# A change to a kernel

A Trainium2 kernel in Tile. Each change is traced through the code before it is run; then its result is given, and at the end why.

## The reference

~~~python
import numpy as np
import jax
import jax.numpy as jnp
def _softmax(x, axis=-1):
    return jax.nn.softmax(x, axis=axis)
def _gelu(x):
    return jax.nn.gelu(x, approximate=True)
def _silu(x):
    return jax.nn.silu(x)
def _sigmoid(x):
    return jax.nn.sigmoid(x)
def _layernorm(x, axis=-1, eps=1e-5):
    m = jnp.mean(x, axis=axis, keepdims=True)
    v = jnp.var(x, axis=axis, keepdims=True)
    return (x - m) / jnp.sqrt(v + eps)
def _scatter_add(tgt, idx, src, axis=0):
    return tgt.at[idx].add(src)
def _segment_sum(src, seg, n):
    return jax.ops.segment_sum(src, seg, n)
kernel_name = 'mk_adj_preln_d2_adj_256_8bd7a6'
def setup_inputs(seed: int = 0):
    np.random.seed(seed)
    _w = jnp.asarray
    def _rec_inputs():
        import jax
        import jax.numpy as jnp
        _gk = jax.random.key(seed)
        x = -0.0002928 + 1 * jax.random.normal(jax.random.fold_in(_gk, 1), (16, 1024, 256), jnp.float32)
        _a = jax.random.bernoulli(jax.random.fold_in(_gk, 2), 0.00390625, (1024, 1024))
        _a = jnp.logical_or(_a, jnp.swapaxes(_a, -1, -2))
        _a = jnp.logical_or(_a, jnp.eye(1024, dtype=bool))
        _af = _a.astype(jnp.float32)
        _af = _af * jax.random.uniform(jax.random.fold_in(_gk, 3), (1024, 1024), jnp.float32, 0.05, 5.06092)
        adj = _af
        return x, adj
    x, adj = _rec_inputs()
    def _L0_gnn_setup():
        import jax, jax.numpy as jnp
        import numpy as np
        HEADS = 4
        key = jax.random.key(seed)
        k1, k2, k3 = jax.random.split(key, 3)
        B, N, C = (16, 1024, 256)
        x = jax.random.normal(k1, (B, N, C), dtype=jnp.float32)
        para = jnp.ones((1, C, 32, 32), dtype=jnp.float32)
        adj = jax.random.normal(k2, (N, N), dtype=jnp.float32)
        kv_w = jax.random.normal(k3, (C, 2 * C), dtype=jnp.float32) * 0.02
        return {'x': x, 'para': para, 'adj': adj, 'kv_w': kv_w}
    _L0_gnn_all = _L0_gnn_setup()
    _L0_gnn_in = {k: v for k, v in _L0_gnn_all.items() if k in ('para', 'kv_w', )}
    del _L0_gnn_all
    def _L1_gnn_setup():
        import jax, jax.numpy as jnp
        import numpy as np
        EPS = 1e-05
        def _batchnorm(x, gamma, beta):
            mu = jnp.mean(x, axis=0)
            var = jnp.var(x, axis=0)
            return (x - mu) * jax.lax.rsqrt(var + EPS) * gamma + beta
        key = jax.random.key(seed)
        ks = jax.random.split(key, 4)
        b, n, d, h, o = (32, 2048, 256, 512, 256)
        features = jax.random.normal(ks[0], (b, n, d), dtype=jnp.float32)
        A = jax.random.uniform(ks[1], (n, n), dtype=jnp.float32)
        lim1 = float(np.sqrt(6.0 / (d + h)))
        W1 = jax.random.uniform(ks[2], (h, d), minval=-lim1, maxval=lim1, dtype=jnp.float32)
        b1 = jnp.zeros((h,), jnp.float32)
        lim2 = float(np.sqrt(6.0 / (h + o)))
        W2 = jax.random.uniform(ks[3], (o, h), minval=-lim2, maxval=lim2, dtype=jnp.float32)
        b2 = jnp.zeros((o,), jnp.float32)
        g1 = jnp.ones((h,), jnp.float32)
        be1 = jnp.zeros((h,), jnp.float32)
        g2 = jnp.ones((o,), jnp.float32)
        be2 = jnp.zeros((o,), jnp.float32)
        return {'features': features, 'A': A, 'W1': W1, 'b1': b1, 'g1': g1, 'be1': be1, 'W2': W2, 'b2': b2, 'g2': g2, 'be2': be2}
    _L1_gnn_all = _L1_gnn_setup()
    _L1_gnn_in = {k: v for k, v in _L1_gnn_all.items() if k in ('W1', 'b1', 'g1', 'be1', 'W2', 'b2', 'g2', 'be2', )}
    del _L1_gnn_all
    return {
        "x": x,
        "adj": adj,
        "L0_gnn_para": _L0_gnn_in["para"],
        "L0_gnn_kv_w": _L0_gnn_in["kv_w"],
        "L1_gnn_W1": _L1_gnn_in["W1"],
        "L1_gnn_b1": _L1_gnn_in["b1"],
        "L1_gnn_g1": _L1_gnn_in["g1"],
        "L1_gnn_be1": _L1_gnn_in["be1"],
        "L1_gnn_W2": _L1_gnn_in["W2"],
        "L1_gnn_b2": _L1_gnn_in["b2"],
        "L1_gnn_g2": _L1_gnn_in["g2"],
        "L1_gnn_be2": _L1_gnn_in["be2"],
    }
def reference(x, adj, L0_gnn_para, L0_gnn_kv_w, L1_gnn_W1, L1_gnn_b1, L1_gnn_g1, L1_gnn_be1, L1_gnn_W2, L1_gnn_b2, L1_gnn_g2, L1_gnn_be2):
    import jax
    import jax.numpy as jnp
    def _L0_gnn_ref(x, para, adj, kv_w):
        import jax, jax.numpy as jnp
        import numpy as np
        HEADS = 4
        B, N, C = x.shape
        h = HEADS
        hd = C // h
        fea = jnp.transpose(x, (0, 2, 1))
        c_adj = jnp.mean(fea, axis=1)
        diff = c_adj[:, None, :] - c_adj[:, :, None]
        A = jnp.abs(jnp.abs(jax.nn.sigmoid(diff) - 0.5) - 0.5) * 2.0
        A_s = (A + jnp.transpose(A, (0, 2, 1))) * 0.5
        Wg = adj[None, :, :] * A_s
        g = jnp.einsum('bcn,bnm->bcm', fea, Wg)
        g = jax.nn.relu(g * para.reshape(1, C, N))
        q = jnp.transpose(g, (0, 2, 1)).reshape(B, N, h, hd).transpose(0, 2, 1, 3)
        kv = (x @ kv_w).reshape(B, N, 2, h, hd).transpose(2, 0, 3, 1, 4)
        k, v = (kv[0], kv[1])
        scale = (1.0 + 1e-06) / (np.sqrt(hd) + 1e-06)
        attn = jax.nn.softmax(jnp.einsum('bhnd,bhmd->bhnm', q, k) * scale, axis=-1)
        out = jnp.einsum('bhnm,bhmd->bhnd', attn, v)
        return out.transpose(0, 2, 1, 3).reshape(B, N, C)
    def _L1_gnn_ref(features, A, W1, b1, g1, be1, W2, b2, g2, be2):
        import jax, jax.numpy as jnp
        import numpy as np
        EPS = 1e-05
        def _batchnorm(x, gamma, beta):
            mu = jnp.mean(x, axis=0)
            var = jnp.var(x, axis=0)
            return (x - mu) * jax.lax.rsqrt(var + EPS) * gamma + beta
        b, n, d = features.shape
        A_norm = A + jnp.eye(n, dtype=A.dtype)
        deg = jnp.sum(A_norm, axis=0) + jnp.sum(A_norm, axis=1) - jnp.diagonal(A_norm)
        dinv = jax.lax.rsqrt(deg)
        A_hat = A_norm * dinv[:, None] * dinv[None, :]
        agg = jnp.einsum('nm,bmd->bnd', A_hat, features)
        x = agg.reshape(-1, d)
        h = jax.nn.relu(_batchnorm(x @ W1.T + b1, g1, be1))
        out = h @ W2.T + b2
        out = _batchnorm(out, g2, be2)
        return out.reshape(b, n, -1)
    h = jnp.maximum(_layernorm(x, axis=-1), 0.0)
    x = x + _L0_gnn_ref(h, L0_gnn_para, adj, L0_gnn_kv_w)
    h = jnp.maximum(_layernorm(x, axis=-1), 0.0)
    x = x + _L1_gnn_ref(h, adj, L1_gnn_W1, L1_gnn_b1, L1_gnn_g1, L1_gnn_be1, L1_gnn_W2, L1_gnn_b2, L1_gnn_g2, L1_gnn_be2)
    return x
~~~

## The kernel

This version passes the check below. Parts that the changes do not touch are left out, as marked.

~~~python
import math
from contextlib import ExitStack
import concourse.bass as bass
import concourse.tile as tile
from concourse import mybir
from concourse._compat import with_exitstack
from concourse.masks import make_identity
F32 = mybir.dt.float32
AF = mybir.ActivationFunctionType
ALU = mybir.AluOpType
AX = mybir.AxisListType
PSUM = bass.MemoryType.PSUM
DRAM = bass.MemoryType.DRAM
P = 128
HEADS = 4
EPS = 1e-5
@with_exitstack
def gnn_two_layers_kernel(
    ctx: ExitStack,
    tc: tile.TileContext,
    x: bass.AP,
    adj: bass.AP,
    adj_t: bass.AP,
    para: bass.AP,
    kv_w: bass.AP,
    w1_t: bass.AP,
    w2_t: bass.AP,
    vecs: bass.AP,
    out: bass.AP,
):
    nc = tc.nc
    B, N, C = x.shape
    H1 = w1_t.shape[1]
    NT = N // P
    CC = C // P
    HC = H1 // P
    HD = C // HEADS
    FB = 512
# ... lines 39 to 44 stand in the diff
    ident = const.tile([P, P], F32, name="ident")
    make_identity(nc, ident)
    neg_half = const.tile([P, NT], F32, name="neg_half")
    nc.gpsimd.memset(neg_half, -0.5)
    vec = const.tile([P, 18], F32, name="vec")
    nc.sync.dma_start(out=vec, in_=vecs)
    b1, g1, be1 = (vec[:, i * HC : (i + 1) * HC] for i in range(3))
    b2, g2, be2 = (vec[:, 3 * HC + i * CC : 3 * HC + (i + 1) * CC] for i in range(3))
    stats1 = const.tile([P, HC, B * NH, 6], F32, name="stats1")
# ... lines 54 to 120 stand in the diff
            rstd, shift, tmp = (sm[:, i, :] for i in range(3))
            for t in range(NT):
                nc.vector.bn_stats(st6[:, t, :], src[:, t, :])
                nc.vector.bn_aggr(mv[:, t, :], st6[:, t, :])
            rsqrt(rstd, mv[:, :, 1], EPS, tmp)
# ... lines 126 to 134 stand in the diff
                    src[:, t, :],
# ... lines 136 to 202 stand in the diff
                            kvw[:, k, j * P : (j + 1) * P],
                            ht[:, k, g * FB : (g + 1) * FB],
                            start=(k == 0),
# ... lines 206 to 215 stand in the diff
                        nc.tensor.matmul(
                            pv[:, j, :],
                            ht[:, k, t * P : (t + 1) * P],
                            kvw[:, k, C : 2 * C],
# ... lines 220 to 291 stand in the diff
                            h[:, t, k * P : (k + 1) * P],
                            aht[:, t, g * FB : (g + 1) * FB],
# ... lines 294 to 309 stand in the diff
                    y = p2.tile([P, FB], F32, tag="y", name=f"y_{i}_{j}")
# ... lines 311 to 347 stand in the diff
        io = st.enter_context(tc.tile_pool(name="io", bufs=3))
        ps = st.enter_context(tc.tile_pool(name="ps", bufs=4, space=PSUM))
        def affine(stats, gamma, beta, n, name):
            mv = wp.tile([P, n, 2], F32, name=f"mv_{name}")
            sm = wp.tile([P, 4, n], F32, name=f"sm_{name}")
            for j in range(n):
                nc.vector.bn_aggr(mv[:, j, :], stats[:, j].rearrange("p a s -> p (a s)"))
            s, sh, rstd, tmp = (sm[:, i, :] for i in range(4))
            rsqrt(rstd, mv[:, :, 1], EPS, tmp)
            nc.vector.tensor_mul(s, rstd, gamma)
            nc.vector.tensor_mul(sh, mv[:, :, 0], s)
            nc.vector.tensor_sub(sh, beta, sh)
            return s, sh
        w2 = wp.tile([P, HC, C], F32, name="w2")
        nc.sync.dma_start(out=w2, in_=w2_t.rearrange("(k p) c -> p k c", p=P))
        s1, sh1 = affine(stats1, g1, be1, HC, "1")
        y2 = [yp.tile([P, CC, N], F32, name=f"y2_{b}") for b in range(B)]
        for i in range(B * NH):
            b, g = divmod(i, NH)
            y = io.tile([P, HC, FB], F32, tag="yin", name=f"yin_{i}")
            nc.sync.dma_start(out=y, in_=y1_d[i])
            for j in range(HC):
                nc.scalar.activation(
                    y[:, j, :], y[:, j, :], AF.Relu, bias=sh1[:, j : j + 1], scale=s1[:, j : j + 1]
                )
            for k in range(CC):
                pz = ps.tile([P, FB], F32, tag="pz", name=f"pz_{i}_{k}")
                for j in range(HC):
                    nc.tensor.matmul(
                        pz,
                        w2[:, j, k * P : (k + 1) * P],
                        y[:, j, :],
                        start=(j == 0),
                        stop=(j == HC - 1),
                    )
                dst = y2[b][:, k, g * FB : (g + 1) * FB]
                nc.vector.tensor_scalar_add(dst, pz, b2[:, k : k + 1])
                nc.vector.bn_stats(stats2[:, k, i, :], dst)
        s2, sh2 = affine(stats2, g2, be2, CC, "2")
        for b in range(B):
            xo = io.tile([P, NT, C], F32, tag="xo", name=f"xo_{b}")
            nc.sync.dma_start(out=xo, in_=x1_d[b])
            for k in range(CC):
                nc.scalar.activation(
                    y2[b][:, k, :],
                    y2[b][:, k, :],
                    AF.Identity,
                    bias=sh2[:, k : k + 1],
                    scale=s2[:, k : k + 1],
                )
            for g in range(NT // 2):
                pt = ps.tile([P, 2, C], F32, tag="pz", name=f"pt_{b}_{g}")
                for j in range(2):
                    t = 2 * g + j
                    for k in range(CC):
                        nc.tensor.transpose(
                            pt[:, j, k * P : (k + 1) * P], y2[b][:, k, t * P : (t + 1) * P], ident
                        )
                dst = xo[:, 2 * g : 2 * g + 2, :]
                nc.vector.tensor_add(dst, pt, dst)
            nc.gpsimd.dma_start(out=out[b].rearrange("(t p) c -> p t c", p=P), in_=xo)
def kernel(**inputs):
    import numpy as _np
    import concourse.bacc as _bacc
    from concourse.bass_utils import run_bass_kernel_spmd as _run
    a = {k: _np.asarray(v) for k, v in inputs.items()}
    B, N, C = a["x"].shape
    def columns(v):
        return v.reshape(-1, P).T
    arrays = {
        "x": a["x"],
        "adj": a["adj"],
        "adj_t": a["adj"].T,
        "para": a["L0_gnn_para"].reshape(C, N),
        "kv_w": a["L0_gnn_kv_w"],
        "w1_t": a["L1_gnn_W1"].T,
        "w2_t": a["L1_gnn_W2"].T,
        "vecs": _np.concatenate(
            [columns(a["L1_gnn_" + n]) for n in ("b1", "g1", "be1", "b2", "g2", "be2")], axis=1
        ),
# ... lines 428 to 430 left out
    args = [
        nc.dram_tensor(k, v.shape, mybir.dt.from_np(v.dtype), kind="ExternalInput").ap()
        for k, v in arrays.items()
    ]
    args.append(nc.dram_tensor("out_0_dram", (B, N, C), F32, kind="ExternalOutput").ap())
# ... lines 436 to 439 left out
~~~

## The check

Each version is built for the chip and then run in the instruction-level simulator with its race detector on. The run must end, and the outputs must be finite and agree with the reference within bounds. A version can fail by a data race, a semaphore race, a deadlock, NaN or inf, wrong values, a read of memory that it has not written, or a refusal by the build. The simulator fills memory that was never written with NaN and refuses most reads of bytes that still belong to an earlier tile. Tile gives a tile its slot at its first write; tiles of one tag take their slots in the order in which the code first writes them, while other ready work may be reordered; a deadlock over slots is found when the kernel is built.

## Change 1, to the kernel above

~~~diff
--- before.py
+++ after.py
@@ -39,6 +39,8 @@
     NH = N // FB
     QW = 256
     NQ = N // QW
+    TH = NT // 2
+    NG = NT // 2
     SCALE = (1.0 + 1e-06) / (math.sqrt(HD) + 1e-06)
     const = ctx.enter_context(tc.tile_pool(name="const", bufs=1))
     dram = ctx.enter_context(tc.tile_pool(name="dram", bufs=1, space=DRAM))
@@ -54,67 +56,92 @@
     stats2 = const.tile([P, CC, B * NH, 6], F32, name="stats2")
     x1_d = [dram.tile([P, NT, C], F32, name=f"x1_d{b}") for b in range(B)]
     y1_d = [dram.tile([P, HC, FB], F32, name=f"y1_d{i}") for i in range(B * NH)]
+    UNITS = B * CC * NH
+    seen = const.tile([P, 2, UNITS], F32, name="seen")
+    ones = const.tile([P, HD], F32, name="ones")
+    nc.gpsimd.memset(ones, 1.0)
     def rsqrt(dst, src, add, tmp):
         nc.gpsimd.tensor_scalar_add(tmp, src, add)
         nc.gpsimd.tensor_tensor(dst, tmp, neg_half[:, : dst.shape[1]], op=ALU.pow)
-    with ExitStack() as st:
-        big = st.enter_context(tc.tile_pool(name="big", bufs=1))
-        p1 = st.enter_context(tc.tile_pool(name="p1", bufs=1))
-        p2 = st.enter_context(tc.tile_pool(name="p2", bufs=2))
-        p3 = st.enter_context(tc.tile_pool(name="p3", bufs=3))
-        ps_sc = st.enter_context(tc.tile_pool(name="ps_sc", bufs=2, space=PSUM))
-        ps_tp = st.enter_context(tc.tile_pool(name="ps_tp", bufs=2, space=PSUM))
-        ps_mm = st.enter_context(tc.tile_pool(name="ps_mm", bufs=2, space=PSUM))
-        xs, hs, qs, ks, vs = {}, {}, {}, {}, {}
+    def layers(shifted):
+        kind = "s" if shifted else "f"
+        st = ExitStack()
+        big = st.enter_context(tc.tile_pool(name=f"big_{kind}", bufs=1))
+        p1 = st.enter_context(tc.tile_pool(name=f"p1_{kind}", bufs=1))
+        p2 = st.enter_context(tc.tile_pool(name=f"p2_{kind}", bufs=2))
+        p3 = st.enter_context(tc.tile_pool(name=f"p3_{kind}", bufs=3))
+        p4 = st.enter_context(tc.tile_pool(name=f"p4_{kind}", bufs=4))
+        p5 = st.enter_context(tc.tile_pool(name=f"p5_{kind}", bufs=5))
+        ps_sc = st.enter_context(tc.tile_pool(name=f"ps_sc_{kind}", bufs=2, space=PSUM))
+        ps_o = st.enter_context(tc.tile_pool(name=f"ps_o_{kind}", bufs=1, space=PSUM))
+        ps_mm = st.enter_context(tc.tile_pool(name=f"ps_mm_{kind}", bufs=3, space=PSUM))
+        xs, hs, hts, ats, qs, ks, vs = {}, {}, {}, {}, {}, {}, {}
+        def bank(name):
+            return ps_mm.tile([P, FB], F32, tag="mm", name=name)
         def load_x(b):
-            xs[b] = p2.tile([P, NT, C], F32, tag="x", name=f"x_{b}")
+            xs[b] = p3.tile([P, NT, C], F32, tag="x", name=f"x_{b}")
             nc.sync.dma_start(out=xs[b], in_=x[b].rearrange("(t p) c -> p t c", p=P))
+        def load_adj(q, th, name):
+            t = p3.tile([P, TH, QW], F32, tag="adj", name=name)
+            nc.sync.dma_start(
+                out=t,
+                in_=adj[th * TH * P : (th + 1) * TH * P, q * QW : (q + 1) * QW].rearrange(
+                    "(t p) m -> p t m", p=P
+                ),
+            )
+            return t
         load_x(0)
-        adj_sb = big.tile([P, NT, N], F32, name="adj_sb")
-        nc.sync.dma_start(out=adj_sb, in_=adj.rearrange("(t p) m -> p t m", p=P))
         kvw = big.tile([P, CC, 2 * C], F32, name="kvw")
         nc.sync.dma_start(out=kvw, in_=kv_w.rearrange("(k p) j -> p k j", p=P))
         para_sb = big.tile([P, CC, N], F32, name="para_sb")
         nc.sync.dma_start(out=para_sb, in_=para.rearrange("(k p) n -> p k n", p=P))
+        w1 = big.tile([P, CC, H1], F32, name="w1")
         aht = big.tile([P, NT, N], F32, name="aht")
-        nc.sync.dma_start(out=aht, in_=adj_t.rearrange("(t p) n -> p t n", p=P))
-        w1 = big.tile([P, CC, H1], F32, name="w1")
-        nc.sync.dma_start(out=w1, in_=w1_t.rearrange("(k p) j -> p k j", p=P))
+        rows = big.tile([P, NQ, NT], F32, name="rows")
         def broadcast_row(dst, col, name):
             for g in range(NT // 4):
                 cb = p1.tile([P, 4, P], F32, tag="cb", name=f"cb_{name}_{g}")
                 nc.vector.tensor_copy(
                     cb, col[:, 4 * g : 4 * g + 4].unsqueeze(2).to_broadcast([P, 4, P])
                 )
-                pt = ps_tp.tile([P, FB], F32, tag="tp", name=f"cbp_{name}_{g}")
+                pt = bank(f"cbp_{name}_{g}")
                 for j in range(4):
                     nc.tensor.transpose(pt[:, j * P : (j + 1) * P], cb[:, j, :], ident)
                 nc.scalar.copy(dst[:, g * FB : (g + 1) * FB], pt)
-                yield
+                yield 0.5
         def graph():
+            nc.sync.dma_start(out=w1, in_=w1_t.rearrange("(k p) j -> p k j", p=P))
+            for t in range(NT):
+                nc.sync.dma_start(
+                    out=aht[:, t, :], in_=adj_t.rearrange("(t p) n -> p t n", p=P)[:, t, :]
+                )
             sm = big.tile([P, 6, NT], F32, name="deg")
             row, diag, col, deg, tmp, dinv = (sm[:, i, :] for i in range(6))
-            nc.vector.tensor_reduce(row, adj_sb, AX.X, ALU.add)
+            nc.vector.tensor_reduce(row, rows.rearrange("p q t -> p t q"), AX.X, ALU.add)
+            yield 0.5
             for t in range(NT):
                 blk = aht[:, t, t * P : (t + 1) * P]
                 nc.vector.tensor_add(blk, blk, ident)
                 db = p1.tile([P, P], F32, tag="cb", name=f"db_{t}")
                 nc.vector.tensor_mul(db, blk, ident)
                 nc.vector.tensor_reduce(diag[:, t : t + 1], db, AX.X, ALU.add)
-            yield
-            nc.vector.tensor_reduce(col, aht, AX.X, ALU.add)
+                nc.vector.tensor_reduce(col[:, t : t + 1], aht[:, t, :], AX.X, ALU.add)
+                yield 1.0
             nc.vector.tensor_add(deg, col, row)
             nc.vector.tensor_sub(deg, deg, diag)
             rsqrt(dinv, deg, 1.0, tmp)
-            yield
+            yield 2.0
             dbc = p1.tile([P, N], F32, tag="cbc", name="dbc")
             yield from broadcast_row(dbc, dinv, "deg")
             for t in range(NT):
                 nc.vector.scalar_tensor_tensor(
                     aht[:, t, :], aht[:, t, :], dinv[:, t : t + 1], dbc, op0=ALU.mult, op1=ALU.mult
                 )
-            yield
-        def norm_relu(src, tag, b, acc=None):
+                yield 1.0
+        csums = {}
+        def norm_relu(b, first):
+            tag = "a" if first else "b"
+            src = xs[b]
             st6 = p2.tile([P, NT, 6], F32, tag="st6", name=f"st6_{tag}_{b}")
             mv = p2.tile([P, NT, 2], F32, tag="mv", name=f"mv_{tag}_{b}")
             sm = p2.tile([P, 3, NT], F32, tag="lnsm", name=f"lnsm_{tag}_{b}")
@@ -126,9 +153,10 @@
             nc.vector.scalar_tensor_tensor(
                 shift, mv[:, :, 0], -1.0, rstd, op0=ALU.mult, op1=ALU.mult
             )
-            yield
+            if first:
+                csums[b] = p2.tile([P, NT], F32, tag="csum", name=f"csum_{b}")
             h = p1.tile([P, NT, C], F32, tag="h", name=f"h_{tag}_{b}")
-            hs[b] = h
+            hs[tag, b] = h
             for t in range(NT):
                 nc.scalar.activation(
                     h[:, t, :],
@@ -136,67 +164,69 @@
                     AF.Relu,
                     bias=shift[:, t : t + 1],
                     scale=rstd[:, t : t + 1],
-                    accum_out=None if acc is None else acc[:, t : t + 1],
+                    accum_out=csums[b][:, t : t + 1] if first else None,
                 )
-            yield
-        def pre(b):
-            csum = p2.tile([P, NT], F32, tag="csum", name=f"csum_{b}")
-            yield from norm_relu(xs[b], "a", b, csum)
-            h = hs[b]
+            yield 0.0
+        def queries(b):
+            h, csum = hs["a", b], csums[b]
             cbc = p1.tile([P, N], F32, tag="cbc", name=f"cbc_{b}")
             yield from broadcast_row(cbc, csum, f"c{b}")
-            def weights(q):
-                w = p2.tile([P, NT, QW], F32, tag="w", name=f"w_{b}_{q}")
-                for t in range(NT):
+            def weights(q, th):
+                a = load_adj(q, th, f"adj_{b}_{q}_{th}")
+                w = p3.tile([P, TH, QW], F32, tag="w", name=f"w_{b}_{q}_{th}")
+                if b == 0:
+                    nc.vector.tensor_reduce(
+                        rows[:, q, th * TH : (th + 1) * TH], a, AX.X, ALU.add
+                    )
+                for t in range(TH):
                     nc.scalar.activation(
                         w[:, t, :],
                         cbc[:, q * QW : (q + 1) * QW],
                         AF.Abs,
-                        bias=csum[:, t : t + 1],
+                        bias=csum[:, th * TH + t : th * TH + t + 1],
                         scale=-1.0,
                     )
                 nc.scalar.activation(w, w, AF.Tanh, scale=-0.5 / C)
-                nc.vector.scalar_tensor_tensor(
-                    w, w, 1.0, adj_sb[:, :, q * QW : (q + 1) * QW], op0=ALU.add, op1=ALU.mult
-                )
+                nc.vector.scalar_tensor_tensor(w, w, 1.0, a, op0=ALU.add, op1=ALU.mult)
                 return w
-            w_next = weights(0)
-            yield
+            ws = [weights(0, 0), weights(0, 1)]
             ht = p1.tile([P, CC, N], F32, tag="ht", name=f"ht_{b}")
+            hts[b] = ht
             for k in range(CC):
                 for g in range(NH):
-                    pt = ps_tp.tile([P, FB], F32, tag="tp", name=f"htp_{b}_{k}_{g}")
+                    pt = bank(f"htp_{b}_{k}_{g}")
                     for j in range(FB // P):
                         t = g * (FB // P) + j
                         nc.tensor.transpose(
                             pt[:, j * P : (j + 1) * P], h[:, t, k * P : (k + 1) * P], ident
                         )
                     nc.scalar.copy(ht[:, k, g * FB : (g + 1) * FB], pt)
-                    yield
-            qs[b] = [p3.tile([P, N], F32, tag="q", name=f"q_{b}_{k}") for k in range(CC)]
+                    yield 0.5
+            qs[b] = [p4.tile([P, N], F32, tag="q", name=f"q_{b}_{k}") for k in range(CC)]
             for q in range(NQ):
-                w = w_next
-                if q + 1 < NQ:
-                    w_next = weights(q + 1)
-                yield
+                now, ws = ws, []
                 for k in range(CC):
-                    pg = ps_mm.tile([P, FB], F32, tag="mm", name=f"pg_{b}_{q}_{k}")
+                    pg = bank(f"pg_{b}_{q}_{k}")
                     for t in range(NT):
                         nc.tensor.matmul(
                             pg[:, :QW],
                             h[:, t, k * P : (k + 1) * P],
-                            w[:, t, :],
+                            now[t // TH][:, t % TH, :],
                             start=(t == 0),
                             stop=(t == NT - 1),
                         )
                     dst = qs[b][k][:, q * QW : (q + 1) * QW]
                     nc.vector.tensor_mul(dst, pg[:, :QW], para_sb[:, k, q * QW : (q + 1) * QW])
                     nc.scalar.activation(dst, dst, AF.Relu, scale=SCALE)
-                    yield
+                    if q + 1 < NQ:
+                        ws.append(weights(q + 1, k))
+                    yield 3.5
+        def keys_values(b):
+            ht = hts[b]
             ks[b] = [p3.tile([P, N], F32, tag="k", name=f"k_{b}_{k}") for k in range(CC)]
             for j in range(CC):
                 for g in range(NH):
-                    pk = ps_mm.tile([P, FB], F32, tag="mm", name=f"pk_{b}_{j}_{g}")
+                    pk = bank(f"pk_{b}_{j}_{g}")
                     for k in range(CC):
                         nc.tensor.matmul(
                             pk,
@@ -206,10 +236,10 @@
                             stop=(k == CC - 1),
                         )
                     nc.scalar.copy(ks[b][j][:, g * FB : (g + 1) * FB], pk)
-                    yield
-            vs[b] = p2.tile([P, NT, C], F32, tag="v", name=f"v_{b}")
+                    yield 1.75
+            vs[b] = [p3.tile([P, NT, P], F32, tag="v", name=f"v_{b}_{k}") for k in range(CC)]
             for g in range(NT // 2):
-                pv = ps_mm.tile([P, 2, C], F32, tag="mm", name=f"pv_{b}_{g}")
+                pv = bank(f"pv_{b}_{g}").rearrange("p (j c) -> p j c", j=2)
                 for j in range(2):
                     t = 2 * g + j
                     for k in range(CC):
@@ -220,72 +250,18 @@
                             start=(k == 0),
                             stop=(k == CC - 1),
                         )
-                nc.vector.tensor_copy(vs[b][:, 2 * g : 2 * g + 2, :], pv)
-                yield
-        def scores(b, k, t):
-            sc = [
-                ps_sc.tile([P, N], F32, tag="sc", name=f"sc_{b}_{k}_{t}_{e}") for e in range(2)
-            ]
+                for k in range(CC):
+                    nc.vector.tensor_copy(
+                        vs[b][k][:, 2 * g : 2 * g + 2, :], pv[:, :, k * P : (k + 1) * P]
+                    )
+                yield 1.75
+        def aggregate(b):
+            h = hs["b", b]
+            at = p1.tile([P, NH, CC, FB], F32, tag="ht", name=f"at_{b}")
+            ats[b] = at
             for g in range(NH):
-                for e in range(2):
-                    r0 = e * HD
-                    nc.tensor.matmul(
-                        sc[e][:, g * FB : (g + 1) * FB],
-                        qs[b][k][r0 : r0 + HD, t * P : (t + 1) * P],
-                        ks[b][k][r0 : r0 + HD, g * FB : (g + 1) * FB],
-                        start=True,
-                        stop=True,
-                    )
-            made = []
-            for e in range(2):
-                sm = p3.tile([P, 3], F32, tag="smx", name=f"smx_{b}_{k}_{t}_{e}")
-                nc.vector.tensor_reduce(sm[:, 0:1], sc[e], AX.X, ALU.max, negate=True)
-                pr = p3.tile([P, N], F32, tag="p", name=f"p_{b}_{k}_{t}_{e}")
-                nc.scalar.activation(
-                    pr, sc[e], AF.Exp, bias=sm[:, 0:1], accum_out=sm[:, 1:2]
-                )
-                nc.vector.reciprocal(sm[:, 2:3], sm[:, 1:2])
-                made.append((pr, sm))
-            return made
-        def attend(b, hd, t, pr, sm):
-            pts = []
-            for g in range(NH):
-                tp = ps_tp.tile([P, FB], F32, tag="tp", name=f"tp_{b}_{hd}_{t}_{g}")
-                for j in range(FB // P):
-                    m = g * (FB // P) + j
-                    nc.tensor.transpose(
-                        tp[:, j * P : (j + 1) * P], pr[:, m * P : (m + 1) * P], ident
-                    )
-                pt = p3.tile([P, FB], F32, tag="pt", name=f"pt_{b}_{hd}_{t}_{g}")
-                if g % 2 == 0:
-                    nc.scalar.copy(pt, tp)
-                else:
-                    nc.vector.tensor_copy(pt, tp)
-                pts.append(pt)
-            po = ps_mm.tile([P, FB], F32, tag="mm", name=f"po_{b}_{hd}_{t}")
-            for m in range(NT):
-                g, j = divmod(m, FB // P)
-                nc.tensor.matmul(
-                    po[:, :HD],
-                    pts[g][:, j * P : (j + 1) * P],
-                    vs[b][:, m, hd * HD : (hd + 1) * HD],
-                    start=(m == 0),
-                    stop=(m == NT - 1),
-                )
-            dst = xs[b][:, t, hd * HD : (hd + 1) * HD]
-            nc.vector.scalar_tensor_tensor(
-                dst, po[:, :HD], sm[:, 2:3], dst, op0=ALU.mult, op1=ALU.add
-            )
-        def post(b, after_norm=None):
-            nc.gpsimd.dma_start(out=x1_d[b], in_=xs[b])
-            yield from norm_relu(xs[b], "b", b)
-            h = hs[b]
-            if after_norm is not None:
-                after_norm()
-            for g in range(NH):
-                at = p1.tile([P, CC, FB], F32, tag="at", name=f"at_{b}_{g}")
                 for k in range(CC):
-                    pa = ps_mm.tile([P, FB], F32, tag="mm", name=f"pa_{b}_{g}_{k}")
+                    pa = bank(f"pa_{b}_{g}_{k}")
                     for t in range(NT):
                         nc.tensor.matmul(
                             pa,
@@ -294,16 +270,21 @@
                             start=(t == 0),
                             stop=(t == NT - 1),
                         )
-                    nc.vector.tensor_copy(at[:, k, :], pa)
-                    yield
+                        if t % 4 == 3 and t + 1 < NT:
+                            yield 3.45
+                    nc.vector.tensor_copy(at[:, g, k, :], pa)
+                    yield 3.45
+        def hidden(b):
+            at = ats[b]
+            for g in range(NH):
                 i = b * NH + g
                 for j in range(HC):
-                    py = ps_mm.tile([P, FB], F32, tag="mm", name=f"py_{i}_{j}")
+                    py = bank(f"py_{i}_{j}")
                     for k in range(CC):
                         nc.tensor.matmul(
                             py,
                             w1[:, k, j * P : (j + 1) * P],
-                            at[:, k, :],
+                            at[:, g, k, :],
                             start=(k == 0),
                             stop=(k == CC - 1),
                         )
@@ -311,37 +292,223 @@
                     nc.scalar.activation(y, py, AF.Identity, bias=b1[:, j : j + 1])
                     nc.vector.bn_stats(stats1[:, j, i, :], y)
                     nc.gpsimd.dma_start(out=y1_d[i][:, j, :], in_=y)
-                    yield
+                    yield 1.75
+        def normed(b):
+            nc.gpsimd.dma_start(out=x1_d[b], in_=xs[b])
+            yield from norm_relu(b, False)
+        def load_and_norm(b):
+            load_x(b)
+            yield 0.0
+            yield from norm_relu(b, True)
         def background(b):
             if b == 0:
-                load_x(1)
                 yield from graph()
+            if b + 1 < B:
+                yield from queries(b + 1)
+            if b > 0:
+                yield from normed(b - 1)
+            if b + 1 < B:
+                yield from keys_values(b + 1)
+            if b > 0:
+                yield from aggregate(b - 1)
+            if b + 2 < B:
+                yield from load_and_norm(b + 2)
+            if b > 0:
+                yield from hidden(b - 1)
+        def run(*parts):
+            for part in parts:
+                for _ in part:
+                    pass
+        def shifted_attention(b):
+            for hd in range(HEADS):
+                k, e = divmod(hd, 2)
+                r = slice(e * HD, (e + 1) * HD)
+                for t in range(NT):
+                    name = f"{b}_{hd}_{t}"
+                    sc = ps_sc.tile([P, N], F32, tag="sc", name=f"sc_{name}")
+                    for g in range(NH):
+                        nc.tensor.matmul(
+                            sc[:, g * FB : (g + 1) * FB],
+                            qs[b][k][r, t * P : (t + 1) * P],
+                            ks[b][k][r, g * FB : (g + 1) * FB],
+                            start=True,
+                            stop=True,
+                        )
+                    sm = p2.tile([P, 3], F32, tag="smx", name=f"smx_{name}")
+                    nc.vector.tensor_reduce(sm[:, 0:1], sc, AX.X, ALU.max, negate=True)
+                    pr = p5.tile([P, N], F32, tag="p", name=f"p_{name}")
+                    nc.scalar.activation(
+                        pr, sc, AF.Exp, bias=sm[:, 0:1], accum_out=sm[:, 1:2]
+                    )
+                    nc.vector.reciprocal(sm[:, 2:3], sm[:, 1:2])
+                    pt = p5.tile([P, N], F32, tag="p", name=f"pt_{name}")
+                    for g in range(NH):
+                        tp = bank(f"tp_{name}_{g}")
+                        for j in range(FB // P):
+                            m = g * (FB // P) + j
+                            nc.tensor.transpose(
+                                tp[:, j * P : (j + 1) * P], pr[:, m * P : (m + 1) * P], ident
+                            )
+                        nc.scalar.copy(pt[:, g * FB : (g + 1) * FB], tp)
+                    po = bank(f"po_{name}")
+                    for m in range(NT):
+                        nc.tensor.matmul(
+                            po[:, :HD],
+                            pt[:, m * P : (m + 1) * P],
+                            vs[b][k][:, m, r],
+                            start=(m == 0),
+                            stop=(m == NT - 1),
+                        )
+                    dst = xs[b][:, t, hd * HD : (hd + 1) * HD]
+                    nc.vector.scalar_tensor_tensor(
+                        dst, po[:, :HD], sm[:, 2:3], dst, op0=ALU.mult, op1=ALU.add
+                    )
+        def scores(b, k, f, g):
+            made = []
+            for m in (2 * g, 2 * g + 1):
+                sc = ps_sc.tile([P, 2, FB], F32, tag="sc", name=f"sc_{b}_{k}_{f}_{m}")
+                for e in range(2):
+                    r = slice(e * HD, (e + 1) * HD)
+                    nc.tensor.matmul(
+                        sc[:, e, :],
+                        ks[b][k][r, m * P : (m + 1) * P],
+                        qs[b][k][r, f * FB : (f + 1) * FB],
+                        start=True,
+                        stop=True,
+                    )
+                pr = p5.tile([P, 2, FB], F32, tag="p", name=f"p_{b}_{k}_{f}_{m}")
+                nc.scalar.activation(pr, sc, AF.Exp)
+                made.append(pr)
+            return made
+        class Unit:
+            def __init__(self, b, k, f):
+                self.at = (b, k, f)
+                self.name = f"{b}_{k}_{f}"
+                self.acc = None
+            def add(self, pr):
+                if self.acc is None:
+                    self.acc = p1.tile([P, 2, FB], F32, tag="acc", name=f"acc_{self.name}")
+                    self.held = pr
+                elif self.held is not None:
+                    nc.vector.tensor_add(self.acc, self.held, pr)
+                    self.held = None
+                else:
+                    nc.vector.tensor_add(self.acc, self.acc, pr)
+            def values(self, g, prs):
+                b, k, f = self.at
+                if g == 0:
+                    self.o = ps_o.tile([P, FB], F32, tag="o", name=f"o_{self.name}")
+                for i, pr in enumerate(prs):
+                    m = 2 * g + i
+                    for e in range(2):
+                        r = slice(e * HD, (e + 1) * HD)
+                        nc.tensor.matmul(
+                            self.o[r, :],
+                            vs[b][k][:, m, r],
+                            pr[:, e, :],
+                            start=(m == 0),
+                            stop=(m == NT - 1),
+                        )
+                if g == NG - 1:
+                    self.os = p1.tile([P, FB], F32, tag="os", name=f"os_{self.name}")
+                    nc.scalar.copy(self.os, self.o)
+            def divide(self):
+                b, k, f = self.at
+                sums = bank(f"sums_{self.name}")
+                for e in range(2):
+                    r = slice(e * HD, (e + 1) * HD)
+                    nc.tensor.matmul(
+                        sums[r, :], ones, self.acc[:, e, :], start=True, stop=True
+                    )
+                inv = p1.tile([P, FB], F32, tag="inv", name=f"inv_{self.name}")
+                nc.vector.reciprocal(inv, sums)
+                nc.vector.tensor_mul(self.os, self.os, inv)
+                u = (b * CC + k) * NH + f
+                nc.vector.tensor_reduce(seen[:, 0, u : u + 1], inv, AX.X, ALU.max)
+                nc.vector.tensor_reduce(seen[:, 1, u : u + 1], inv, AX.X, ALU.min)
+            def finish(self):
+                b, k, f = self.at
+                pt = bank(f"ot_{self.name}")
+                for j in range(FB // P):
+                    nc.tensor.transpose(
+                        pt[:, j * P : (j + 1) * P], self.os[:, j * P : (j + 1) * P], ident
+                    )
+                dst = xs[b][:, f * (FB // P) : (f + 1) * (FB // P), k * P : (k + 1) * P]
+                nc.vector.tensor_add(dst, pt.rearrange("p (j c) -> p j c", c=P), dst)
+        def attention(first_step):
+            units = [Unit(b, k, f) for b in range(B) for k in range(CC) for f in range(NH)]
+            steps = [(u, g) for u in units for g in range(NG)]
+            per_graph = CC * NH * NG
+            before = None
+            bg, done = iter(()), 0.0
+            for s in range(len(steps) + 1):
+                ended = None
+                if before is not None:
+                    (unit, g), prs = before
+                    unit.values(g, prs)
+                    if g == NG - 1:
+                        unit.divide()
+                        ended = unit
+                if s == len(steps):
+                    ended.finish()
+                    break
+                unit, g = steps[s]
+                b = unit.at[0]
+                if s % per_graph == 0:
+                    run(bg)
+                    bg, done = background(b), 0.0
+                    total = (27.0 + 14.0 + 3.0) * (b + 1 < B) + (27.6 + 14.0) * (b > 0)
+                    total += 22.0 * (b == 0)
+                prs = scores(*unit.at, g)
+                due = total * (s % per_graph + 1) / per_graph
+                if ended is not None and b == B - 1:
+                    ended.finish()
+                    ended = None
+                adds = list(prs)
+                while done < due:
+                    cost = next(bg, None)
+                    if adds:
+                        unit.add(adds.pop(0))
+                    if cost is None:
+                        break
+                    done += cost
+                for pr in adds:
+                    unit.add(pr)
+                if ended is not None:
+                    ended.finish()
+                before = (steps[s], prs)
+            run(bg)
+        with st:
+            if shifted:
+                for b in range(B):
+                    if b == 0:
+                        run(norm_relu(0, True), queries(0), graph(), keys_values(0))
+                    else:
+                        run(load_and_norm(b), queries(b), keys_values(b))
+                    shifted_attention(b)
+                    run(normed(b), aggregate(b), hidden(b))
             else:
-                more = b + 1 < B
-                yield from post(b - 1, (lambda: load_x(b + 1)) if more else None)
-            if b + 1 < B:
-                yield from pre(b + 1)
-        for _ in pre(0):
-            pass
-        units = [(b, k, t) for b in range(B) for k in range(CC) for t in range(NT)]
-        per_graph = CC * NT
-        PIECES = 46
-        made = scores(*units[0])
-        bg = iter(())
-        for i, (b, k, t) in enumerate(units):
-            u = i % per_graph
-            if u == 0:
-                bg = background(b)
-            for _ in range((u + 1) * PIECES // per_graph - u * PIECES // per_graph):
-                next(bg, None)
-            if u == per_graph - 1:
-                for _ in bg:
-                    pass
-            attend(b, 2 * k, t, *made[0])
-            attend(b, 2 * k + 1, t, *made[1])
-            made = scores(*units[i + 1]) if i + 1 < len(units) else None
-        for _ in post(B - 1):
-            pass
+                with tc.manual_schedule(engines={mybir.EngineType.PE}):
+                    run(norm_relu(0, True), queries(0), keys_values(0), load_and_norm(1))
+                    attention(0)
+                    run(normed(B - 1), aggregate(B - 1), hidden(B - 1))
+    layers(False)
+    with ExitStack() as st:
+        fp = st.enter_context(tc.tile_pool(name="fp", bufs=1))
+        fps = st.enter_context(tc.tile_pool(name="fps", bufs=1, space=PSUM))
+        ext = fp.tile([P, 4], F32, name="ext")
+        nc.vector.tensor_reduce(ext[:, 0:1], seen[:, 0, :], AX.X, ALU.max)
+        nc.vector.tensor_reduce(ext[:, 1:2], seen[:, 1, :], AX.X, ALU.min)
+        nc.vector.tensor_scalar(ext[:, 0:1], ext[:, 0:1], 1e25, None, op0=ALU.is_le)
+        nc.vector.tensor_scalar(ext[:, 1:2], ext[:, 1:2], 1e-30, None, op0=ALU.is_ge)
+        nc.vector.tensor_mul(ext[:, 2:3], ext[:, 0:1], ext[:, 1:2])
+        good = fps.tile([P, 1], F32, name="good")
+        nc.tensor.matmul(good[0:1, :], ext[:, 2:3], ones[:, 0:1], start=True, stop=True)
+        bad = fp.tile([1, 1], mybir.dt.int32, name="bad")
+        nc.vector.tensor_scalar(bad, good[0:1, :], -1.0, float(P), op0=ALU.mult, op1=ALU.add)
+        again = nc.values_load(bad[0:1, 0:1], min_val=0, max_val=P)
+    with tc.If(again > 0):
+        layers(True)
     with ExitStack() as st:
         wp = st.enter_context(tc.tile_pool(name="wp", bufs=1))
         yp = st.enter_context(tc.tile_pool(name="yp", bufs=1))
~~~

### Trace

1. Hunks in order.
 - Constants: `TH`, `NG` = 4.
 - `const` gains `seen` [P,2,64] and `ones` [P,64]. The body becomes `layers(shifted)`, with pools per kind. `adj` streams in halves, with row sums into `rows`.
 - `graph`, `norm_relu`, `queries`, `keys_values`, `aggregate` and `hidden` are generators that yield costs. Tags are x, adj, w, k, v (3 slots), q (4), p (5), sc (2×2 banks), o (1 bank), mm (3 banks).
 - Attention is transposed: exp without a maximum, sums by a ones matmul, a PE order from `manual_schedule`, and a range test feeding `tc.If(again > 0)`.

2. Space. PSUM: sc is 4 KiB twice = 4 banks, o 1, mm 3, which is 8 of 8. `fps` opens after `with st:` has closed those pools.
 SBUF per partition: const about 6,000; big 4096+8192+4096+32768+128+192 = 49,472; p1 2048+4096+8192+8192+4096+2048+2048 = 30,720; p2 about 5,000; p3 3×(8192+4×4096) = 73,728; p4 16,384; p5 20,480. The total is about 201,800 bytes against about 212,990, so it fits by some 11 KB.

3. First writes. `rows[:, q, th * TH : ...]` is filled for q 0..3 and th 0,1 during `queries(0)`, which runs before `graph()` reads it on both paths. `w1` and `aht` are loaded in `graph()`, inside `background(0)`; `aggregate(0)` and `hidden(0)` come in `background(1)`. `seen` column `(b*CC+k)*NH+f` covers 0..63 before the reduction. `csums[2]` is written at the end of `background(0)` and read in `background(1)`; two slots suffice.

4. PSUM groups. In `values`, `self.o[r, :]` holds two interleaved groups in one bank, each with `start=(m == 0)`. Does the second start clear the first's bits? HD is 64, so they cover partitions 0–63 and 64–127. The Trainium skill's PSUM page makes the zero region bank × written quadrants, so the groups are independent. `sums[r, :]` is split the same way. In `scores`, e=0 and e=1 use row tiles 0 and 64, but `sc[:, e, :]` is 2 KiB per e, hence separate banks; the page's row-tile hazard needs a shared bank. Slot reuse waits on the Exp.

5. Does acc, os or o get overwritten early? For unit 0, g=3 is at s=3. At s=4 `values` finishes o, copies os, and `divide` reads acc; only afterwards does unit 1 call `add`. Its o starts at s=5. `finish` reads os in s=4; the next os copy is at s=8. One slot each is enough. For p, two tiles of step s and two of s-1 are live: four of five.

6. x ordering. `normed(b-1)` must follow the last `finish` of graph b-1, which falls at the first step of graph b, after the background slice. For a middle b, `queries(b+1)` costs 31 and the first due is 85.6/16 = 5.35, so `normed` comes near step 5, after the finish. For b=15 there are no queries, but `b == B - 1` calls `ended.finish()` before the slice. x_{b+2} needs x_{b-1}'s slot, and `load_and_norm(b+2)` follows `normed(b-1)`. For tag h: a_{b+1} is read by queries, then b_{b-1} by aggregate, then a_{b+2}; sequential. ht and at alternate, each read out first.

7. Tag k with three slots and PE in written order: can k_{b+1}_1 be wanted before k_b_0 is released? Middle graph: done = 31 after queries. At s=5 due is 32.1, so j0g0 runs (32.75). At s=6 due is 37.45, so j0g1 (34.5), j1g0 (36.25) and j1g1 (38.0) run. The copies into k_{b+1}_1 therefore precede step 7's scores, the last readers of k_b_0, in the text. PE is not blocked: the two `pk` matmul groups take two mm banks and their ACT copies wait. Next on PE are `values` of step 6 (g=2, no divide) and step 7's `scores`; neither takes an mm bank. Step 7's sc slots need only step 6's Exps, emitted earlier than the waiting copies. The scores end, k_b_0 is freed, and the copies proceed.

8. Tag v, same question. At s=7 due is 42.8: pv g0 (39.75), g1 (41.5), g2 (43.25), then stop. The copies into v_{b+1}_1 wait for v_b_0, last read by `values` of step 7 at s=8. Three pv groups hold all three mm banks. At s=8 `unit.values(g, prs)` is issued before `unit.divide()` takes `sums`, and values takes no mm bank. A fourth pv before that would have closed a cycle, but the count stops at three. The Exps for step 7 need p slots freed by earlier values and adds, and ready DVE and ACT work may pass the waiting copies. The order resolves.

9. b=0: total is 66, 4.125 per step. Graph 19.5 plus queries 31 gives 50.5; j=1 starts at 54, reached at s=13, well after step 7. b=14 costs as a middle graph; b=15 writes no new k or v.

10. w slots: two of `now` plus `weights(q+1, 0)` fill three; `weights(q+1, 1)` is written after the k=1 matmuls that last read `now[0]`. The adj halves follow in turn. Aggregate holds one pa bank across yields, and sums and ot fit in the other two.

11. Values. q is nonnegative and of order ten, k about 0.23 per element, so scores stay near a few units with tails far below 69; Exp is finite and inv lies between 1e-30 and 1e25. Each ext product is 1, good = 128 and `bad` = 0, so the If body is skipped. The body must still build: its order is sequential, with tp, po and sc within their slots. The ones matmul writes the sum to all 64 rows of a head, matching the transposed o. Operands: `reciprocal(inv, sums)` and the final add have one PSUM input each; GpSimd touches no PSUM.

12. Weighing. No unordered pair, unwritten read or space overrun was found. The riskiest new access is the v_{b+1}_1 copy with every mm bank held; it closes because `unit.values(g, prs)` precedes `unit.divide()`. A slot deadlock at build is the leading residual, then a refusal around the runtime If. The forecast is a pass.

Verdict before the run: it passes the check (chance of passing: 75 in 100).

### Result

The version passed the check. It also gave the right result on a Trainium2 chip.

## Why change 1 passed

A near version gave wrong values:

~~~text
output 0 (16, 1024, 256): relative error 2.921e-02 (under 2e-2 is asked for); farthest at (14, 773, 240): -0.817354142665863 for 0.2676917016506195
~~~

From that version to this one:

~~~diff
--- before.py
+++ after.py
@@ -462,4 +462,7 @@
                 prs = scores(*unit.at, g)
                 due = total * (s % per_graph + 1) / per_graph
+                if ended is not None and b == B - 1:
+                    ended.finish()
+                    ended = None
                 adds = list(prs)
                 while done < due:
~~~

The place that the near version broke is the order between a graph's last `ended.finish()` and `normed(b - 1)`, which stores `xs[b - 1]` to `x1_d[b - 1]` and normalises it. At the first step of graph b, `ended` is the last unit of graph b-1. For b = 1 to 14, `queries(b + 1)` costs 31 and the first slice is due only 85.6/16 = 5.35, so `normed` comes several steps later. At b = 15 there are no queries. The slice, due 41.6/16 = 2.6, begins with `nc.gpsimd.dma_start(out=x1_d[b], in_=xs[b])`. The added `if ended is not None and b == B - 1:` runs `ended.finish()` first.

Without those lines, the store and the norm of `xs[14]` are written before the add of the last unit of graph 14, (14, 1, 1). That unit covers rows 512 to 1023 and columns 128 to 255. The message's farthest point, (14, 773, 240), lies in that block. Tile orders the conflicting accesses to one tile as the code writes them, so a read written before the add is properly ordered and takes the old bytes. That fits finite wrong values and no race. That this block alone loses its attention term is likely; the message prints one element.

The trace in hindsight. Step 6 decided it: "`ended.finish()` before the slice" is the line that the near version lacks. Step 12 instead named the `v` copy as riskiest; no run shown tests that, although the pass settles its deadlock doubt. The counts of steps 7 and 8 hold: 38.0 rises to 43.25 against 42.8, three `pv` groups.

Step 11, "q is nonnegative and of order ten", is true only of the reference's q, before the scale, and false of the kernel's q tile. About 9 neighbours, mean weight 2.56 and mean h 0.4 give g near 9, and `AF.Relu, scale=SCALE` divides by 8, so q is near 1.1. The scores of a few units still follow. Steps 7 and 8 assume that `manual_schedule` keeps PE in written order, which no printed line defines. The pass also settles the doubt about building the runtime If.

To carry over. When a software pipeline defers a unit's last add behind a background slice, check at the first and last graph, where parts of the slice drop out, that no store or norm of that buffer is written before the add. Tile keeps the written order of conflicting accesses and will not flag it.
